# A change to a kernel

A Trainium2 kernel in raw Bass. Each change is traced through the code before it is run; then its result is given, and at the end why.

## The inputs

From the reference program:

~~~python
kernel_name = 'mk_adj_resnorm_d1_adj_1024_13214b'
_drawn_inputs = setup_inputs
def setup_inputs(seed: int = 0):
    np.random.seed(seed)
    _w = jnp.asarray
    def _rec_inputs():
        import jax
        import jax.numpy as jnp
        _gk = jax.random.key(seed)
        x = -0.000125 + 0.9999 * jax.random.normal(jax.random.fold_in(_gk, 1), (16, 1024, 1024), jnp.float32)
        _a = jax.random.bernoulli(jax.random.fold_in(_gk, 2), 0.03125, (16, 1024, 1024))
        _a = jnp.logical_or(_a, jnp.swapaxes(_a, -1, -2))
        _a = jnp.logical_or(_a, jnp.eye(1024, dtype=bool))
        _af = _a.astype(jnp.float32)
        _af = _af * jax.random.uniform(jax.random.fold_in(_gk, 3), (16, 1024, 1024), jnp.float32, 0.05, 0.999994)
        adj = _af
        return x, adj
    x, adj = _rec_inputs()
    def _L0_gnn_setup():
        import jax, jax.numpy as jnp
        import numpy as np
        B, N, H, E = (64, 512, 1024, 4)
        BN_EPS = 1e-05
        key = jax.random.key(seed)
        ks = jax.random.split(key, 6)
        x = jax.random.normal(ks[0], (B, N, H), dtype=jnp.float32)
        adj = jax.random.uniform(ks[1], (B, N, N), dtype=jnp.float32)
        stdv = 1.0 / np.sqrt(H)
        expert_w = jax.random.uniform(ks[2], (E, H, H), minval=-stdv, maxval=stdv, dtype=jnp.float32)
        r_std = 1.0 / np.sqrt(H)
        router_w = jax.random.uniform(ks[3], (H, E), minval=-r_std, maxval=r_std, dtype=jnp.float32)
        router_b = jax.random.uniform(ks[4], (E,), minval=-r_std, maxval=r_std, dtype=jnp.float32)
        bn_gamma = jnp.ones((E, H), dtype=jnp.float32)
        bn_beta = jnp.zeros((E, H), dtype=jnp.float32)
        return {'x': x, 'adj': adj, 'router_w': router_w, 'router_b': router_b, 'expert_w': expert_w, 'bn_gamma': bn_gamma, 'bn_beta': bn_beta}
    _L0_gnn_all = _L0_gnn_setup()
    _L0_gnn_in = {k: v for k, v in _L0_gnn_all.items() if k in ('router_w', 'router_b', 'expert_w', 'bn_gamma', 'bn_beta', )}
    del _L0_gnn_all
    return {
        "x": x,
        "adj": adj,
        "L0_gnn_router_w": _L0_gnn_in["router_w"],
        "L0_gnn_router_b": _L0_gnn_in["router_b"],
        "L0_gnn_expert_w": _L0_gnn_in["expert_w"],
        "L0_gnn_bn_gamma": _L0_gnn_in["bn_gamma"],
        "L0_gnn_bn_beta": _L0_gnn_in["bn_beta"],
    }
def setup_inputs(seed=0):
    import zlib
    import numpy as np
    out = dict(_drawn_inputs(seed))
    spreads = {'L0_gnn_bn_gamma': (1.0, 0.2), 'L0_gnn_bn_beta': (0.0, 0.1)}
    factors = {}
    for name, (base, spread) in spreads.items():
        noise = np.random.default_rng([zlib.crc32(name.encode()), seed]).standard_normal(out[name].shape)
        drawn = base * np.exp(spread * noise) if base else spread * noise
        out[name] = jnp.asarray(drawn.astype(out[name].dtype))
    for name, factor in factors.items():
        out[name] = (out[name] * factor).astype(out[name].dtype)
    return out
~~~

## The kernel

This version passes the check below. Parts that the changes do not touch are left out, as marked.

~~~python
from contextlib import ExitStack
import concourse.bass as bass
from concourse import mybir
F32 = mybir.dt.float32
F32R = mybir.dt.float32r
BF16 = mybir.dt.bfloat16
U32 = mybir.dt.uint32
ALU = mybir.AluOpType
ACT = mybir.ActivationFunctionType
AX_X = mybir.AxisListType.X
P = 128
BANK = 512
BN_EPS = 1e-5
LN_EPS = 1e-5
STEPS = 7
RUNS = 2
ALL = RUNS * STEPS
def graph_layer(nc, x, adj, router_w, router_b, expert_w, bn_gamma, bn_beta, y):
    B, N, H = x.shape
    E = router_w.shape[1]
    K = expert_w.shape[2]
    C = H // P
    HALF = N // 2
    HC = C // 2
    assert N == H == K and C == 8 and E == 4 and HALF == BANK
    SCORES = 8
    GB = 2 * E * C
    QUADRANT = 32
# ... lines 29 to 34 stand in the diff
    outT_blocks = outT.rearrange("b (i c p) (j n) -> b i j p c n", i=2, p=P, j=2)
    outT_units = outT.rearrange("b (c p) (j n) -> b j p c n", p=P, j=2)
    TILES = HALF // P
    x_units = x.rearrange("b (j t p) h -> (b j) p t h", j=2, p=P)
    y_units = y.rearrange("b (j t p) h -> (b j) p t h", j=2, p=P)
    with ExitStack() as whole:
        def sem(name):
            return whole.enter_context(nc.semaphore(name))
        def sb(name, shape, dt=F32):
            return whole.enter_context(nc.sbuf_tensor(name, shape, dt))
        KB = 1024
        at = -(-nc.sbuf_base // 32) * 32
        sb("region", [P, (200 * KB + at - nc.sbuf_base) // 4])
        ADJ, LSRC, ZT, SR, TR, OUT, RAW = (at + n * 32 * KB for n in range(7))
        def place(name, shape, offset, dt=F32):
            return nc.alloc_sbuf_tensor_at(name, shape, dt, offset=offset)
        adjT = place("adjT", [P, C, N], ADJ)
        L = [place(f"l{n}", [P, HC, HALF], LSRC + n * 8 * KB) for n in range(4)]
        zT = place("zT", [P, C, N], ZT)
        out = place("out", [P, C, N], OUT)
        s_hi = [place(f"s_hi{q}", [P, 2, HALF], SR + q * 8 * KB, F32R) for q in range(4)]
        s_lo = [place(f"s_lo{q}", [P, 2, HALF], SR + q * 8 * KB + 4 * KB, F32R) for q in range(4)]
        s_sum = [place(f"s_sum{q}", [P, 2, HALF], SR + q * 8 * KB + 4 * KB) for q in range(4)]
        t_hi = [place(f"t_hi{q}", [P, 2, HALF], TR + q * 8 * KB, F32R) for q in range(4)]
# ... lines 59 to 65 stand in the diff
        out_u = [place(f"out_u{s}", [P, C, HALF], o) for s, o in enumerate(SLOT_AT)]
        x_u = [place(f"x_u{s}", [P, TILES, H], o + 16 * KB) for s, o in enumerate(SLOT_AT)]
        x_last = [place(f"x_last{j}", [P, TILES, H], ADJ + j * 16 * KB) for j in range(2)]
        ones = sb("ones", [P, P])
        ident = sb("ident", [P, P])
        sums = sb("sums", [P, B, C, 3])
        junk = sb("junk", [P, N], BF16)
# ... lines 73 to 79 stand in the diff
        r_b = sb("r_b", [1, SCORES])
        quadrant_sums = sb("quadrant_sums", [P, H // QUADRANT])
        shares = sb("shares", [P, SCORES])
        scores = sb("scores", [1, SCORES])
# ... lines 84 to 88 left out
        ln_stats = place("ln_stats", [P, TILES, 2, 6], RAW)
        ln_var_eps = place("ln_var_eps", [P, TILES], RAW + 256)
        ln_mv = place("ln_mv", [P, TILES, 2], RAW + 320)
        ln_scale = [place(f"ln_scale{i}", [P, TILES], RAW + 384 + 32 * i) for i in range(SLOTS)]
# ... lines 93 to 100 stand in the diff
            return tile[:, chunks, j * HALF:(j + 1) * HALF]
        def part(tile, u):
            return tile[:, 2 * u:2 * u + 2, :]
# ... lines 104 to 113 stand in the diff
        adj_turned = sem("adj_turned")
        combined = sem("combined")
# ... lines 116 to 122 stand in the diff
        out_stored = [sem(f"out_stored{n}") for n in range(4)]
        squared = sem("squared")
        bn_steps, bn_var, bn_inverse, bn_ready = (sem(n) for n in ("bn_steps", "bn_var", "bn_inverse", "bn_ready"))
        out_in = [sem(f"out_in{s}") for s in range(SLOTS)]
        x_in = [sem(f"x_in{s}") for s in range(SLOTS)]
        x_last_in = [sem(f"x_last_in{j}") for j in range(2)]
        y_last_stored = [sem(f"y_last_stored{j}") for j in range(2)]
        y_stored = [sem(f"y_stored{s}") for s in range(SLOTS)]
        relu_done, tile_turned, tile_added, ln_taken, ln_aggregated, ln_var, ln_inverse, ln_ready, y_ready = (
            sem(n) for n in ("relu_done", "tile_turned", "tile_added", "ln_taken", "ln_aggregated", "ln_var",
# ... lines 133 to 137 left out
        def combined_after(b, j, n):
            return b * 32 + (j // STEPS * 16 + n)
        ACT_FIRST, DVE_FIRST = 5, 3
        def act_evac_after(b, run, n):
            return b * 10 + (ACT_FIRST + 5 * run + n)
        def dve_evac_after(b, run, n):
            return b * 6 + (DVE_FIRST + 3 * run + n)
        def l_landed(b, run):
# ... lines 146 to 151 stand in the diff
                def load_adj(tile, src, landed):
# ... lines 153 to 172 stand in the diff
                def load_experts(b):
                    sp.wait_ge(chosen, b + 1)
                    sp.sem_inc(carried, 1)
# ... lines 176 to 183 stand in the diff
                    load_x(n, b + 1)
                with sp.Fori(0, B - 1) as b:
# ... lines 186 to 202 stand in the diff
                def load_out(graph, j, s):
                    sp.dma_start(out_u[s][:], outT_units[graph, j]).then_inc(out_in[s], 16)
                def load_rows(unit, s):
                    sp.dma_start(x_u[s][:], x_units[unit]).then_inc(x_in[s], 16)
                for n in range(4):
                    sp.wait_ge(out_stored[n], 16 * B)
                sp.wait_ge(lo_ready, splits_after(last, ALL - 1, 1))
# ... lines 210 to 212 left out
                sp.wait_ge(pairs_done, pairs_after(last, ALL - 2, 1))
# ... lines 214 to 225 left out
                with sp.Fori(0, UNITS // SLOTS - 1) as i:
                    for s in range(SLOTS):
                        sp.wait_ge(tile_turned, i * (SLOTS * TILES) + (2 + s + 1) * TILES)
                        load_out(i * 3 + (3 + s // 2), s % 2, s)
                        sp.wait_ge(y_stored[s], i * 16 + 16)
                        load_rows(i * SLOTS + (SLOTS + s), s)
            @block.gpsimd
            def _(pool):
                pool.memset(ones[:], 1.0).then_inc(const_ready, 1)
                pool.memset(ident[:], 0.0).then_inc(const_ready, 1)
                pool.wait_ge(const_ready, 2)
# ... lines 237 to 256 stand in the diff
                def inverse(unit, n):
                    pool.wait_ge(ln_var, unit + 1)
                    pool.tensor_tensor(ln_scale[n][:], ln_var_eps[:], minus_half[:, 0, 0:TILES],
                                       ALU.pow).then_inc(ln_inverse, 1)
                for j in range(2):
                    inverse(j, j)
                with pool.Fori(0, UNITS // SLOTS) as i:
                    for s in range(SLOTS):
# ... lines 265 to 273 stand in the diff
                    for t in range(2):
                        for i in range(HC):
                            rows = slice(i * P, (i + 1) * P)
                            for n, (st, mv) in enumerate(((s_hi, t_hi), (s_hi, t_lo), (s_lo, t_hi))):
                                last = pe.matmul(acc[bank_set][:, i, :], st[q][:, t, rows], mv[q][:, t, :],
# ... lines 279 to 284 stand in the diff
                        if s == 0:
                            pe.wait_ge(dve_evac, dve_evac_after(b, run, 0))
                        if s == 1:
                            pe.wait_ge(act_evac, act_evac_after(b, run, 0))
                        if s == 3:
                            pe.wait_ge(dve_evac, dve_evac_after(b, run, 1))
                        if s in (2, 4, 5, 6):
                            pe.wait_ge(act_evac, act_evac_after(b, run, {2: 1, 4: 2, 5: 3, 6: 4}[s]))
                        for u in range(2):
# ... lines 294 to 320 stand in the diff
                    pe.wait_ge(relu_done, unit + 1)
                    for t in range(TILES):
                        pe.wait_ge(tile_added, unit * TILES + (t + 1))
                        for c in range(C):
                            last = pe.transpose(tile_ps[t][:, c * P:(c + 1) * P], rows_of(c, t), ident[:])
                        last.then_inc(tile_turned, 1)
                for j in range(2):
                    turn_unit(j, lambda c, t: out[:, c, j * HALF + t * P:j * HALF + (t + 1) * P])
                with pe.Fori(0, UNITS // SLOTS) as i:
                    for s in range(SLOTS):
# ... lines 331 to 343 stand in the diff
                    act.sem_inc(s, 16)
                def prepare(b, j, u):
                    b, j = b + j // ALL, j % ALL
                    run, s = divmod(j, STEPS)
                    q = (2 * j + u) % 4
                    r = zT if run else adjT
                    if s == 0:
                        act.wait_ge(l_in[0], l_landed(b, run))
                    elif s == 1:
                        act.wait_ge(l_in[1], l_landed(b, run))
# ... lines 354 to 385 left out
                def evacuate(b, j):
                    run, s = divmod(j, STEPS)
                    if s not in (0, 2, 3, 4, 6):
                        return
                    dest = out if run else zT
                    i2, j2 = {0: (0, 0), 2: (1, 0), 3: (1, 1), 4: (0, 1), 6: (0, 1)}[s]
                    if run and s != 6:
                        act.wait_ge(out_stored[2 * i2 + j2], b * 16 + 16)
                    if s == 6:
                        act.wait_ge(dve_evac, dve_evac_after(b, run, 2))
                    act.wait_ge(pairs_done, pairs_after(b, j, 1))
                    if run and s == 6:
                        act.sem_inc(carried, 1)
                        for c in range(HC):
                            last = act.activation(out[:, c, HALF:N], acc[(run + s) % 2][:, c, :], ACT.Copy,
                                                  accum_out=sums_of(b, c, 1))
# ... lines 402 to 439 stand in the diff
                        act.sem_inc(carried, 1)
                    for c in range(C):
                        last = act.activation(unit_out(c), unit_out(c), ACT.Relu,
                                              bias=shift[:, graph, c:c + 1], scale=scale[:, graph, c:c + 1])
                    last.then_inc(relu_done, 1)
                def normalise_and_store(unit, rows, n, dest, stored):
                    act.wait_ge(ln_ready, unit + 1)
                    for t in range(TILES):
                        last = act.activation(rows[:, t, :], rows[:, t, :], ACT.Identity,
# ... lines 449 to 476 left out
            def _(dve):
# ... lines 478 to 483 left out
                def turn_next(b, c):
                    turn(c, adj_raw[c % RAWS], (adj_in[c % RAWS], b * 256 + 64 * (c // RAWS + 2)))
                def prepare(b, j, u):
# ... lines 487 to 490 left out
                    r11, r12, r21, r22 = (quarter(r, i, jj, u) for i in range(2) for jj in range(2))
                    l11, l12, l21, l22 = (part(t, u) for t in L)
                    def combine(dest, a, c, op):
                        dve.tensor_tensor(dest, a, c, op).then_inc(combined, 1)
# ... lines 495 to 502 stand in the diff
                        base = 4 + 5 * u
                        if run == 0 and u == 0:
                            dve.wait_ge(adj_turned, b * C + C)
                        if run == 1 and u == 0:
                            dve.wait_ge(act_evac, act_evac_after(b, 0, 5))
                            dve.wait_ge(dve_evac, dve_evac_after(b, 0, 3))
                        combine(r11, r12, r11, ALU.subtract)
                        dve.wait_ge(combined, combined_after(b, j, 4))
# ... lines 511 to 526 left out
                def add_and_sum(b, first, half, other):
                    for c in range(HC):
                        dest = out[:, first + c, half * HALF:(half + 1) * HALF]
                        last = dve.scalar_tensor_tensor(out=dest, in0=dest, scalar=1.0, in1=other(c), op0=ALU.mult,
                                                        op1=ALU.add, accum_out=sums_of(b, first + c, half))
                    last.then_inc(dve_evac, 1)
                def add_product(b, j):
                    run, s = divmod(j, STEPS)
                    dest = quarter(out if run else zT, 0 if s == 1 else 1, 0)
                    dve.wait_ge(act_evac, act_evac_after(b, run, 1 if s == 1 else 2))
                    dve.wait_ge(pairs_done, pairs_after(b, j, 1))
                    if run:
                        add_and_sum(b, 0 if s == 1 else HC, 0, lambda c: acc[(run + s) % 2][:, c, :])
                    else:
                        dve.tensor_tensor(dest, dest, acc[(run + s) % 2][:], ALU.add).then_inc(dve_evac, 1)
                def add_c22(b, run):
                    tile = out if run else zT
                    dve.wait_ge(act_evac, act_evac_after(b, run, 4))
                    if run:
                        add_and_sum(b, HC, 1, lambda c: out[:, c, HALF:N])
                    else:
                        dve.tensor_tensor(quarter(tile, 1, 1), quarter(tile, 1, 1), quarter(tile, 0, 1),
                                          ALU.add).then_inc(dve_evac, 1)
# ... lines 550 to 556 stand in the diff
                    dve.tensor_reduce(quadrant_sums[:].rearrange("p (a k) -> p a k", a=2),
                                      free.rearrange("p a (k i) -> p a k i", i=QUADRANT), AX_X,
                                      ALU.add).then_inc(router_dve, 1)
                    dve.wait_ge(router_dve, b * 5 + 3)
                    dve.tensor_tensor(weighted, r_w[:].rearrange("p k e -> p e k"),
                                      quadrant_sums[:].unsqueeze(1).to_broadcast([P, SCORES, H // QUADRANT]),
# ... lines 563 to 571 stand in the diff
                    dve.max(best[:], scores[:]).then_inc(router_dve, 1)
                    dve.wait_ge(router_dve, b * 5 + 5)
                    dve.sem_inc(carried, 1)
                    dve.max_index(best_at[:], best[:], scores[:]).then_inc(chosen, 1)
# ... lines 576 to 617 stand in the diff
                    dve.wait_ge(bn_steps, done[0])
# ... lines 619 to 624 stand in the diff
                    then(dve.tensor_reduce(per_count[:], is_expert[:], AX_X, ALU.add))
                    then(dve.tensor_scalar(per_count[:], per_count[:], float(N), 1.0, ALU.mult, ALU.max))
                    then(dve.reciprocal(per_count[:], per_count[:]))
                def batch_norm_factors(n):
                    chunks = PARTS[n]
                    dve.wait_ge(squared, (B - 1) * C + (n + 1) * HC + 1)
                    dve.wait_ge(act_evac, act_evac_after(B - 1, 1, 5))
                    products = bn_scratch[:, 0:E * B * HC]
                    by_expert = products.rearrange("p (e b c) -> p e b c", e=E, b=B)
                    of_graph = is_expert[:].unsqueeze(3).to_broadcast([P, E, B, HC])
                    count_of = per_count[:].unsqueeze(2).to_broadcast([P, E, HC])
                    then(dve.tensor_tensor(sums[:, :, chunks, 0], sums[:, :, chunks, 0], sums[:, :, chunks, 1], ALU.add))
                    for m, moment in ((0, mean), (2, var)):
                        total = sums[:, :, chunks, m]
                        then(dve.tensor_tensor(by_expert, total.unsqueeze(1).to_broadcast([P, E, B, HC]),
                                               of_graph, ALU.mult))
                        then(dve.tensor_reduce(moment[:], by_expert.rearrange("p e b c -> p e c b"), AX_X, ALU.add))
                        then(dve.tensor_tensor(moment[:], moment[:], count_of, ALU.mult))
                    then(dve.tensor_tensor(mean_sq[:], mean[:], mean[:], ALU.mult))
                    then(dve.tensor_tensor(var[:], var[:], mean_sq[:], ALU.subtract))
                    dve.tensor_scalar(var[:], var[:], BN_EPS, None, ALU.add).then_inc(bn_var, 1)
                    dve.wait_ge(bn_inverse, n + 1)
                    then(dve.tensor_tensor(var[:], var[:], gamma_beta[:, 0, :, chunks], ALU.mult))
                    then(dve.tensor_tensor(mean[:], mean[:], var[:], ALU.mult))
                    then(dve.tensor_tensor(mean[:], gamma_beta[:, 1, :, chunks], mean[:], ALU.subtract))
                    by_graph = products.rearrange("p (b c e) -> p b c e", e=E, b=B)
                    expert_of = is_expert[:].rearrange("p e b -> p b e").unsqueeze(2).to_broadcast([P, B, HC, E])
                    for table, own in ((var, scale), (mean, shift)):
                        then(dve.tensor_tensor(by_graph, expert_of,
                                               table[:].rearrange("p e c -> p c e").unsqueeze(1).to_broadcast([P, B, HC, E]),
# ... lines 655 to 667 stand in the diff
                    for t in range(TILES):
                        dve.wait_ge(tile_turned, unit * TILES + (t + 1))
                        dve.tensor_tensor(rows[:, t, :], rows[:, t, :], tile_ps[t], ALU.add).then_inc(tile_added, 1)
                        dve.wait_ge(tile_added, unit * TILES + (TILES + t + 1))
                        for half in range(2):
                            last = dve.bn_stats(ln_stats[:, t, half, :], rows[:, t, half * BANK:(half + 1) * BANK])
                        last.then_inc(ln_taken, 1)
                    dve.wait_ge(ln_taken, unit * TILES + TILES)
                    dve.sem_inc(carried, 1)
                    for t in range(TILES):
                        last = dve.bn_aggr(ln_mv[:, t, :], ln_stats[:, t].rearrange("p a s -> p (a s)"))
# ... lines 679 to 703 left out
~~~

## The check

Each version is built for the chip and then run in the instruction-level simulator with its race detector on. The run must end, and the outputs must be finite and agree with the reference within bounds. A version can fail by a data race, a semaphore race, a deadlock, NaN or inf, wrong values, a read of memory that it has not written, or a refusal by the build. The simulator fills memory that was never written with NaN and refuses most reads of bytes that still belong to an earlier tile. The race detector takes semaphore waits and drains, with what follows from them, as order. Queue order serves between TensorE's matmuls and transposes, except in the row-tile case below; on another engine it does not order a compute instruction's write after an earlier compute instruction's read, whatever the distance. It also counts as data races, when nothing orders them, two engines on one PSUM bank and 32-partition quadrant, reads included; two matmuls from different row tiles of one tiling mode into one bank and quadrant; and two Pool instructions in which different Q7 cores both read or both write the same 16 partitions, the cores being counted from each operand's start partition. A wait on an engine's compute instruction covers its earlier compute instructions. Most reads of SBUF or PSUM bytes last written under another tensor's name are refused, padding included.

## Change 1, to the kernel above

~~~diff
--- before.py
+++ after.py
@@ -29,6 +29,7 @@
     QUADS = P // QUADRANT
     RAWS = 2
     adj_blocks = adj.rearrange("b (c i r) (j m) -> b c j r i m", i=QUADS, r=QUADRANT, j=QUADS)
+    x_rows = x.rearrange("b (c p) (i h) -> b c p i h", p=P, i=2)
     x_blocks = x.rearrange("b (j c r) (i h) -> b i j r c h", j=QUADS, r=QUADRANT, i=2)
     w_blocks = expert_w.rearrange("e (j t p) (i k) -> e i j p t k", j=2, p=P, i=2)
     outT = nc.dram_tensor("outT_scratch", (B, K, N), F32, kind="Internal").ap()
@@ -59,7 +60,7 @@
         t_lo = [place(f"t_lo{q}", [P, 2, HALF], TR + q * 8 * KB + 4 * KB, F32R) for q in range(4)]
         t_sum = [place(f"t_sum{q}", [P, 2, HALF], TR + q * 8 * KB + 4 * KB) for q in range(4)]
         adj_raw = [place(f"adj_raw{i}", [P, QUADS, N // QUADS], RAW + i * 4 * KB) for i in range(RAWS)]
-        adj_first = [place(f"adj_first{i}", [P, QUADS, N // QUADS], OUT + i * 4 * KB) for i in range(C - RAWS)]
+        adj_first = [place(f"adj_first{i}", [P, QUADS, N // QUADS], ZT + i * 4 * KB) for i in range(C - RAWS)]
         bn_scratch = place("bn_scratch", [P, 2 * KB], RAW)
         SLOT_AT = (LSRC, ZT, SR, TR, ADJ, OUT)
         SLOTS = len(SLOT_AT)
@@ -73,7 +74,7 @@
         scale, shift = sb("scale", [P, B, C]), sb("shift", [P, B, C])
         choice = sb("choice", [1, B])
         choice_all = sb("choice_all", [P, B])
-        gb_rows = place("gb_rows", [GB, P], ZT)
+        gb_rows = place("gb_rows", [GB, P], RAW)
         gamma_beta = sb("gamma_beta", [P, 2, E, C])
         minus_half = sb("minus_half", [P, E, HC])
         r_w = sb("r_w", [P, H // QUADRANT, SCORES])
@@ -93,8 +94,9 @@
         ln_shift = [place(f"ln_shift{i}", [P, TILES], RAW + 640 + 32 * i) for i in range(SLOTS)]
         acc = [whole.enter_context(nc.psum_tensor(f"acc{i}", [P, HC, BANK], F32)) for i in range(2)]
         tile_ps = [acc[t // 2][:, 2 * (t % 2):2 * (t % 2) + 2, :].rearrange("p a b -> p (a b)") for t in range(4)]
-        p_scores = acc[1][0:1, HC - 1, 0:SCORES]
-        p_gb = acc[1][:, 0, 0:GB]
+        p_first_scores = acc[1][0:1, HC - 1, 0:SCORES]
+        p_scores = acc[0][0:1, HC - 1, 0:SCORES]
+        p_gb = acc[0][:, 0, 0:GB]
         p_choice = acc[0][:, HC - 1, 0:B]
         def quarter(tile, i, j, u=None):
             chunks = slice(i * HC, (i + 1) * HC) if u is None else slice(i * HC + 2 * u, i * HC + 2 * u + 2)
@@ -104,10 +106,10 @@
         def sums_of(b, c, k):
             return sums[:, bass.ds(b, 1), c, k:k + 1].rearrange("p a b -> p (a b)")
         L11, L12, L21, L22 = L
-        xs = quarter(zT, 0, 1)
+        xs = quarter(out, 0, 1)
         const_ready = sem("const_ready")
         carried = sem("carried")
-        gb_in, gb_turned, router_in = sem("gb_in"), sem("gb_turned"), sem("router_in")
+        gb_in, router_in = sem("gb_in"), sem("router_in")
         l_in = [sem(f"l_in{n}") for n in range(4)]
         adj_in = [sem(f"adj_in{n}") for n in range(RAWS)]
         adj_first_in = [sem(f"adj_first_in{n}") for n in range(C - RAWS)]
@@ -116,7 +118,7 @@
         hi_ready, lo_ready = sem("hi_ready"), sem("lo_ready")
         pairs_done = sem("pairs_done")
         act_evac, dve_evac = sem("act_evac"), sem("dve_evac")
-        x_added = sem("x_added")
+        x_summed, x_sums_joined = sem("x_summed"), sem("x_sums_joined")
         shares_ready, scored, router_dve = sem("shares_ready"), sem("scored"), sem("router_dve")
         scores_read, chosen, choice_noted, choice_spread = (sem(n) for n in (
             "scores_read", "chosen", "choice_noted", "choice_spread"))
@@ -146,6 +148,11 @@
             return b * 80 + (64 if run == 0 else 80)
         PARTS = [slice(HC, C), slice(0, HC)]
         UNITS = 2 * (B - 1)
+        def load_x_block(queue, n, b):
+            i, half = n // 2, n % 2
+            for j in range(QUADS):
+                queue.dma_start(L[n][j * QUADRANT:(j + 1) * QUADRANT],
+                                x_blocks[b, i, j][:, half * HC:(half + 1) * HC, :]).then_inc(l_in[n], 16)
         with nc.Block() as block:
             @block.sync
             def _(sp):
@@ -153,20 +160,15 @@
                     for j in range(QUADS):
                         sp.dma_start(tile[j * QUADRANT:(j + 1) * QUADRANT], src[j]).then_inc(landed, 16)
                 def load_x(n, b):
-                    i, half = n // 2, n % 2
-                    for j in range(QUADS):
-                        sp.dma_start(L[n][j * QUADRANT:(j + 1) * QUADRANT],
-                                     x_blocks[b, i, j][:, half * HC:(half + 1) * HC, :]).then_inc(l_in[n], 16)
+                    load_x_block(sp, n, b)
                 for c in range(RAWS):
                     load_adj(adj_raw[c], adj_blocks[0, c], adj_in[c])
-                for c in range(RAWS, HC):
+                for c in range(RAWS, C):
                     load_adj(adj_first[c - RAWS], adj_blocks[0, c], adj_first_in[c - RAWS])
-                load_x(0, 0)
-                load_x(1, 0)
-                for c in range(HC, C):
-                    load_adj(adj_first[c - RAWS], adj_blocks[0, c], adj_first_in[c - RAWS])
-                load_x(2, 0)
-                load_x(3, 0)
+                for j in range(QUADS):
+                    sp.dma_start(r_w[j * QUADRANT:(j + 1) * QUADRANT, :, 0:E],
+                                 router_w.rearrange("(k r) e -> r k e", r=QUADRANT)).then_inc(router_in, 16)
+                sp.dma_start(r_b[:, 0:E], router_b.rearrange("(a e) -> a e", a=1)).then_inc(router_in, 16)
                 def load_next_adj(b, c):
                     sp.wait_ge(adj_turned, b * C + (C + c - 1))
                     load_adj(adj_raw[c % RAWS], adj_blocks[b + 1, c], adj_in[c % RAWS])
@@ -176,8 +178,6 @@
                     e = sp.value_load(best_at[0:1, 0:1], min_val=0, max_val=E - 1)
                     for n, step in ((0, 3), (2, 4), (3, 5), (1, 6)):
                         sp.wait_ge(lo_ready, splits_after(b, step, 1))
-                        if n == 2:
-                            sp.wait_ge(x_added, b * 6 + 6)
                         sp.dma_start(L[n][:], w_blocks[e, n // 2, n % 2]).then_inc(l_in[n], 16)
                 def load_next_x(b, n, step):
                     sp.wait_ge(lo_ready, splits_after(b, STEPS + step, 1))
@@ -186,17 +186,21 @@
                     for c in range(RAWS):
                         load_next_adj(b, c)
                     load_experts(b)
-                    for c in (2, 3, 4):
-                        load_next_adj(b, c)
                     load_next_x(b, 0, 3)
+                    load_next_adj(b, 2)
+                    load_next_adj(b, 3)
+                    load_next_x(b, 2, 4)
+                    load_next_adj(b, 4)
                     load_next_adj(b, 5)
-                    load_next_x(b, 2, 4)
+                    load_next_x(b, 3, 5)
                     load_next_adj(b, 6)
-                    load_next_x(b, 3, 5)
                     load_next_adj(b, 7)
                     load_next_x(b, 1, 6)
                 last = B - 1
                 load_experts(last)
+                for n, table in enumerate((bn_gamma, bn_beta)):
+                    sp.dma_start(gb_rows[n * E * C:(n + 1) * E * C, :],
+                                 table.rearrange("e (c p) -> (e c) p", p=P)).then_inc(gb_in, 16)
                 sp.wait_ge(lo_ready, splits_after(last, 6, 1))
                 for j in range(2):
                     sp.dma_start(x_last[j][:], x_units[2 * last + j]).then_inc(x_last_in[j], 16)
@@ -237,20 +241,23 @@
                 pool.affine_select(out=ident[:], in_=ident[:], compare_op=ALU.not_equal, fill=1.0, base=0,
                                    pattern=[[-1, P]], channel_multiplier=1).then_inc(const_ready, 1)
                 pool.memset(minus_half[:], -0.5).then_inc(const_ready, 1)
-                with pool.Fori(0, B) as b:
-                    pool.wait_ge(l_in[0], l_landed(b, 0))
-                    pool.wait_ge(l_in[1], l_landed(b, 0))
-                    for u in range(2):
-                        pool.tensor_tensor(part(xs, u), part(L11, u), part(L12, u), ALU.add).then_inc(x_added, 1)
-                    pool.wait_ge(x_added, b * 6 + 2)
-                    pool.tensor_tensor(part(xs, 0), part(xs, 0), part(xs, 1), ALU.add).then_inc(x_added, 1)
-                    pool.wait_ge(x_added, b * 6 + 3)
-                    pool.tensor_tensor(xs[:, 0, :], xs[:, 0, :], xs[:, 1, :], ALU.add).then_inc(x_added, 1)
-                    pool.wait_ge(combined, combined_after(b, 0, 4))
-                    pool.wait_ge(x_added, b * 6 + 4)
-                    pool.tensor_tensor(xs[:, 1:3, :], part(L21, 0), part(L21, 1), ALU.add).then_inc(x_added, 1)
-                    pool.wait_ge(x_added, b * 6 + 5)
-                    pool.tensor_tensor(xs[:, 1, :], xs[:, 1, :], xs[:, 2, :], ALU.add).then_inc(x_added, 1)
+                def sum_rows(b, c, into, landed):
+                    if landed is not None:
+                        pool.wait_ge(x_summed, landed)
+                        pool.sem_inc(carried, 1)
+                        pool.dma_start(into, x_rows[b, c], accum_op=ALU.add).then_inc(x_summed, 16)
+                    else:
+                        pool.dma_start(into, x_rows[b, c]).then_inc(x_summed, 16)
+                pool.wait_ge(l_in[0], 64)
+                for c in range(C):
+                    sum_rows(0, c, xs[:, 2 * (c % 2):2 * (c % 2) + 2, :], c // 2 * 32 if c > 1 else None)
+                with pool.Fori(0, B - 1) as b:
+                    pool.wait_ge(shares_ready, b + 1)
+                    pool.wait_ge(out_stored[1], b * 16 + 16)
+                    pool.wait_ge(squared, b * C + 1)
+                    pool.sem_inc(carried, 1)
+                    for c in range(C):
+                        sum_rows(b + 1, c, xs[:, 0:2, :], b * 128 + (128 + 16 * c) if c else None)
                 for n in range(len(PARTS)):
                     pool.wait_ge(bn_var, n + 1)
                     pool.tensor_tensor(var[:], var[:], minus_half[:], ALU.pow).then_inc(bn_inverse, 1)
@@ -265,9 +272,6 @@
                         inverse(i * SLOTS + (2 + s), s)
             @block.tensor
             def _(pe):
-                pe.wait_ge(const_ready, 3)
-                pe.wait_ge(gb_in, 32)
-                pe.transpose(p_gb, gb_rows[:], ident[0:GB, 0:GB]).then_inc(gb_turned, 1)
                 def pair(bank_set, step, u):
                     q = (2 * step + u) % 4
                     first, close = step % STEPS in (0, 1, 3) and u == 0, u == 1
@@ -279,6 +283,8 @@
                                                  start=(first and t == 0 and n == 0),
                                                  stop=(close and t == 1 and n == 2), skip_group_check=True)
                     last.then_inc(pairs_done, 1)
+                def no_more(s, u):
+                    pass
                 def run_of(b, run, before_pair):
                     for s in range(STEPS):
                         bank_set = (run + s) % 2
@@ -294,27 +300,30 @@
                             before_pair(s, u)
                             pe.wait_ge(lo_ready, splits_after(b, run * STEPS + s, u))
                             pair(bank_set, run * STEPS + s, u)
-                def graph(b, spread):
-                    def score(s, u):
-                        if (s, u) == (2, 1):
-                            pe.wait_ge(shares_ready, b + 1)
-                            pe.wait_ge(dve_evac, dve_evac_after(b, 0, 1))
-                            pe.matmul(p_scores, ones[:, 0:1], shares[:], start=True, stop=True).then_inc(scored, 1)
-                        if (s, u) == (3, 0):
-                            pe.wait_ge(scores_read, b + 1)
-                    def spread_choice(s, u):
-                        if spread and (s, u) == (2, 1):
-                            pe.wait_ge(choice_noted, B + 1)
-                            pe.wait_ge(dve_evac, dve_evac_after(b, 1, 1))
-                            pe.matmul(p_choice, ones[0:1, :], choice[:], start=True, stop=True).then_inc(choice_spread, 1)
-                        if spread and (s, u) == (3, 0):
-                            pe.wait_ge(bn_steps, 2)
-                    run_of(b, 0, score)
-                    run_of(b, 1, spread_choice)
-                pe.wait_ge(bn_steps, 1)
+                def score(b, run, of, place):
+                    def between(s, u):
+                        if (s, u) == (4, 1):
+                            pe.wait_ge(shares_ready, of + 1)
+                            pe.wait_ge(act_evac, act_evac_after(b, run, 3))
+                            pe.matmul(place, ones[:, 0:1], shares[:], start=True, stop=True).then_inc(scored, 1)
+                        if (s, u) == (5, 0):
+                            pe.wait_ge(scores_read, of + 1)
+                    return between
+                def spread_choice(s, u):
+                    if (s, u) == (2, 1):
+                        pe.wait_ge(choice_noted, B + 1)
+                        pe.wait_ge(gb_in, 32)
+                        pe.wait_ge(dve_evac, dve_evac_after(B - 1, 1, 1))
+                        pe.matmul(p_choice, ones[0:1, :], choice[:], start=True, stop=True)
+                        pe.transpose(p_gb, gb_rows[:], ident[0:GB, 0:GB]).then_inc(choice_spread, 1)
+                    if (s, u) == (3, 0):
+                        pe.wait_ge(bn_steps, 2)
+                pe.wait_ge(const_ready, 3)
+                run_of(0, 0, score(0, 0, 0, p_first_scores))
                 with pe.Fori(0, B - 1) as b:
-                    graph(b, False)
-                graph(B - 1, True)
+                    run_of(b, 1, score(b, 1, b + 1, p_scores))
+                    run_of(b + 1, 0, no_more)
+                run_of(B - 1, 1, spread_choice)
                 pe.wait_ge(act_evac, act_evac_after(B, 0, 0))
                 pe.wait_ge(dve_evac, dve_evac_after(B, 0, 0))
                 def turn_unit(unit, rows_of):
@@ -331,13 +340,8 @@
                         turn_unit(i * SLOTS + (2 + s), lambda c, t: out_u[s][:, c, t * P:(t + 1) * P])
             @block.scalar
             def _(act):
-                for n, table in enumerate((bn_gamma, bn_beta)):
-                    act.dma_start(gb_rows[n * E * C:(n + 1) * E * C, :],
-                                  table.rearrange("e (c p) -> (e c) p", p=P)).then_inc(gb_in, 16)
-                for j in range(QUADS):
-                    act.dma_start(r_w[j * QUADRANT:(j + 1) * QUADRANT, :, 0:E],
-                                  router_w.rearrange("(k r) e -> r k e", r=QUADRANT)).then_inc(router_in, 16)
-                act.dma_start(r_b[:, 0:E], router_b.rearrange("(a e) -> a e", a=1)).then_inc(router_in, 16)
+                for n in range(4):
+                    load_x_block(act, n, 0)
                 act.sem_inc(act_evac, ACT_FIRST)
                 act.sem_inc(squared, 1)
                 for s in out_stored:
@@ -402,38 +406,56 @@
                         last.then_inc(act_evac, 1)
                         return
                     act.activation(quarter(dest, i2, j2), acc[(run + s) % 2][:], ACT.Copy).then_inc(act_evac, 1)
-                def take_squares(b, half):
-                    for n in range(HC):
-                        c = half * HC + n
-                        act.wait_ge(squared, b * C + ((1 - half) * HC + n + 1))
-                        act.sem_inc(carried, 1)
-                        act.activation(junk[:], out[:, c, :], ACT.Square,
-                                       accum_out=sums_of(b, c, 2)).then_inc(squared, 1)
-                def step(b, j, more, store):
+                def square(b, n):
+                    act.wait_ge(squared, b * C + (n + 1))
+                    act.sem_inc(carried, 1)
+                    c = (n + HC) % C
+                    act.activation(junk[:], out[:, c, :], ACT.Square, accum_out=sums_of(b, c, 2)).then_inc(squared, 1)
+                def store(b, half):
+                    for j2 in range(2):
+                        n = 2 * half + j2
+                        act.dma_start(outT_blocks[b, half, j2], quarter(out, half, j2)).then_inc(out_stored[n], 16)
+                def step(b, j):
                     evacuate(b, j)
-                    if more or j + 2 < ALL:
-                        prepare(b, j + 2, 1)
-                    if more or j + 3 < ALL:
-                        prepare(b, j + 3, 0)
+                    prepare(b, j + 2, 1)
+                    if j == ALL - 1:
+                        act.wait_ge(dve_evac, dve_evac_after(b, 1, 3))
+                        square(b, 0)
+                    elif j < 3 and not isinstance(b, int):
+                        square(b - 1, 2 * j + 2)
+                    prepare(b, j + 3, 0)
                     if j == STEPS + 5:
                         act.wait_ge(dve_evac, dve_evac_after(b, 1, 3))
-                        if store:
-                            for j2 in (1, 0):
-                                act.dma_start(outT_blocks[b, 1, j2], quarter(out, 1, j2)).then_inc(out_stored[2 + j2], 16)
-                        take_squares(b, 1)
-                    if j == STEPS + 6:
+                        store(b, 1)
+                    if j == ALL - 1:
+                        square(b, 1)
                         act.wait_ge(act_evac, act_evac_after(b, 1, 5))
-                        if store:
-                            for j2 in (0, 1):
-                                act.dma_start(outT_blocks[b, 0, j2], quarter(out, 0, j2)).then_inc(out_stored[j2], 16)
-                        take_squares(b, 0)
+                        store(b, 0)
+                    elif j < 3 and not isinstance(b, int):
+                        square(b - 1, 2 * j + 3)
                 for j, u in ((0, 0), (0, 1), (1, 0), (1, 1), (2, 0)):
                     prepare(0, j, u)
+                for j in range(STEPS):
+                    step(0, j)
                 with act.Fori(0, B - 1) as b:
-                    for j in range(ALL):
-                        step(b, j, True, True)
-                for j in range(ALL):
-                    step(B - 1, j, False, False)
+                    for j in range(STEPS, ALL):
+                        step(b, j)
+                    for j in range(STEPS):
+                        step(b + 1, j)
+                last = B - 1
+                for j in range(STEPS, ALL):
+                    evacuate(last, j)
+                    if j + 2 < ALL:
+                        prepare(last, j + 2, 1)
+                    if j + 3 < ALL:
+                        prepare(last, j + 3, 0)
+                    if j == STEPS + 5:
+                        act.wait_ge(dve_evac, dve_evac_after(last, 1, 3))
+                        for n in range(HC):
+                            square(last, n)
+                act.wait_ge(act_evac, act_evac_after(last, 1, 5))
+                for n in range(HC, C):
+                    square(last, n)
                 def relu(unit_out, graph, landed=None):
                     if landed is not None:
                         act.wait_ge(*landed)
@@ -495,8 +517,6 @@
                     if s == 1:
                         dve.wait_ge(l_in[2], l_landed(b, run))
                         dve.wait_ge(l_in[3], l_landed(b, run))
-                        if run == 0 and u == 0:
-                            dve.wait_ge(x_added, b * 6 + 2)
                         combine(l11, l11, l21, ALU.subtract)
                         combine(l21, l21, l22, ALU.add)
                     if s == 2:
@@ -550,7 +570,10 @@
                 def share_out(b):
                     two, free = xs[:, 0:2, :], xs[:, 2:4, :]
                     weighted = xs[:, 0, 0:SCORES * (H // QUADRANT)].rearrange("p (e k) -> p e k", e=SCORES)
-                    dve.wait_ge(x_added, b * 6 + 6)
+                    dve.wait_ge(x_summed, b * 128 + 128)
+                    if isinstance(b, int):
+                        dve.tensor_tensor(two, two, free, ALU.add).then_inc(x_sums_joined, 1)
+                        dve.wait_ge(x_sums_joined, 1)
                     dve.transpose(free.rearrange("p a (k i) -> p a k i", i=QUADRANT),
                                   two.rearrange("p a (k i) -> p a k i", i=QUADRANT)).then_inc(router_dve, 1)
                     dve.wait_ge(router_dve, b * 5 + 2)
@@ -563,9 +586,9 @@
                                       ALU.mult).then_inc(router_dve, 1)
                     dve.wait_ge(router_dve, b * 5 + 4)
                     dve.tensor_reduce(shares[:], weighted, AX_X, ALU.add).then_inc(shares_ready, 1)
-                def choose(b):
+                def choose(b, place):
                     dve.wait_ge(scored, b + 1)
-                    dve.scalar_tensor_tensor(out=scores[:], in0=p_scores, scalar=1.0 / N, in1=r_b[:],
+                    dve.scalar_tensor_tensor(out=scores[:], in0=place, scalar=1.0 / N, in1=r_b[:],
                                              op0=ALU.mult, op1=ALU.add).then_inc(scores_read, 1)
                     dve.wait_ge(scores_read, b + 1)
                     dve.sem_inc(carried, 1)
@@ -576,42 +599,49 @@
                     dve.wait_ge(chosen, b + 1)
                     dve.tensor_copy(choice[0:1, bass.ds(b, 1)], best_at[0:1, 0:1]).then_inc(choice_noted, 1)
                     dve.sem_inc(router_dve, 1)
-                def step(b, j, more):
+                def step(b, j):
+                    turning = STEPS < j < STEPS + 5
                     if j % STEPS in (1, 5):
                         add_product(b, j)
-                    if more or j + 2 < ALL:
-                        prepare(b, j + 2, 1)
+                    prepare(b, j + 2, 1)
+                    if turning:
+                        turn_next(b, 2 * (j - STEPS - 1))
                     if j % STEPS == 4:
                         add_c22(b, j // STEPS)
-                    if more or j + 3 < ALL:
-                        prepare(b, j + 3, 0)
-                    if j == 0:
-                        share_out(b)
-                    if j == 1:
-                        choose(b)
-                    if more and 5 <= j < 5 + C:
-                        turn_next(b, j - 5)
+                    prepare(b, j + 3, 0)
+                    if turning:
+                        turn_next(b, 2 * (j - STEPS - 1) + 1)
+                    if j == STEPS + 2:
+                        share_out(b + 1)
+                    if j == STEPS + 3:
+                        choose(b + 1, p_scores)
                 for c in range(HC):
                     turn(c, adj_raw[c] if c < RAWS else adj_first[c - RAWS],
                          (adj_in[c], 64) if c < RAWS else (adj_first_in[c - RAWS], 64))
                 prepare(0, 0, 0)
                 prepare(0, 0, 1)
-                dve.wait_ge(gb_turned, 1)
-                dve.tensor_copy(gamma_beta[:].rearrange("p g e c -> p (g e c)"), p_gb).then_inc(bn_steps, 1)
                 for c in range(HC, C):
                     turn(c, adj_first[c - RAWS], (adj_first_in[c - RAWS], 64))
                 prepare(0, 1, 0)
                 prepare(0, 1, 1)
-                dve.wait_ge(router_in, (QUADS + 1) * 16)
-                for e in range(E, SCORES):
-                    dve.tensor_copy(r_w[:, :, e:e + 1], r_w[:, :, E - 1:E])
-                    last = dve.tensor_copy(r_b[:, e:e + 1], r_b[:, E - 1:E])
-                last.then_inc(router_dve, 1)
                 prepare(0, 2, 0)
+                for j in range(STEPS):
+                    step(0, j)
+                    if j == 2:
+                        dve.wait_ge(router_in, (QUADS + 1) * 16)
+                        for e in range(E, SCORES):
+                            dve.tensor_copy(r_w[:, :, e:e + 1], r_w[:, :, E - 1:E])
+                            last = dve.tensor_copy(r_b[:, e:e + 1], r_b[:, E - 1:E])
+                        last.then_inc(router_dve, 1)
+                        share_out(0)
+                    if j == 3:
+                        choose(0, p_first_scores)
                 with dve.Fori(0, B - 1) as b:
-                    for j in range(ALL):
-                        step(b, j, True)
-                done = [1]
+                    for j in range(STEPS, ALL):
+                        step(b, j)
+                    for j in range(STEPS):
+                        step(b + 1, j)
+                done = [0]
                 def then(instruction):
                     done[0] += 1
                     instruction.then_inc(bn_steps, 1)
@@ -619,6 +649,7 @@
                 def experts_of_graphs():
                     dve.wait_ge(choice_spread, 1)
                     then(dve.tensor_copy(choice_all[:], p_choice))
+                    then(dve.tensor_copy(gamma_beta[:].rearrange("p g e c -> p (g e c)"), p_gb))
                     for e in range(E):
                         last = dve.tensor_scalar(is_expert[:, e, :], choice_all[:], float(e), None, ALU.is_equal)
                     then(last)
@@ -655,13 +686,19 @@
                                                ALU.mult))
                         then(dve.tensor_reduce(own[:, :, chunks], by_graph, AX_X, ALU.add))
                     dve.sem_inc(bn_ready, 1)
-                for j in range(ALL):
-                    step(B - 1, j, False)
+                for j in range(STEPS, ALL):
+                    if j % STEPS in (1, 5):
+                        add_product(B - 1, j)
+                    if j + 2 < ALL:
+                        prepare(B - 1, j + 2, 1)
+                    if j % STEPS == 4:
+                        add_c22(B - 1, 1)
+                    if j + 3 < ALL:
+                        prepare(B - 1, j + 3, 0)
                     if j == STEPS + 1:
                         experts_of_graphs()
-                    if j == ALL - 1:
-                        batch_norm_factors(0)
-                        batch_norm_factors(1)
+                batch_norm_factors(0)
+                batch_norm_factors(1)
                 dve.sem_inc(tile_added, TILES)
                 def add_and_measure(unit, rows, landed, n):
                     dve.wait_ge(*landed)
~~~

### Trace

1. The diff, hunk by hunk.
   - `x_rows` is a new view of x.
   - `adj_first` moves from OUT to ZT, and `gb_rows` moves from ZT to RAW.
   - `p_first_scores` is in acc[1] bank 3; `p_scores`, `p_gb` and `p_choice` are in acc[0].
   - `xs` becomes the (0,1) quarter of `out`.
   - Semaphores `x_summed` and `x_sums_joined` replace `x_added`. `gb_turned` is gone.
   - `load_x_block` is shared. Graph 0's x goes to ACT, and the router and gamma/beta loads go to SP.
   - SP's loop reorders its loads and drops the `x_added` wait.
   - Pool sums x rows by accumulating DMAs.
   - PE moves the score matmul from (2,1) to (4,1) and re-cuts its loop at the run boundary.
   - ACT spreads the squares over later steps, and its loop is re-cut.
   - DVE moves `share_out`/`choose` one graph ahead and changes the `bn_steps` count.

2. Does `adj_first` in ZT get overwritten too early? Six tiles of 4 KB fill ZT to 24 KB. `adj_first[2]`, used for c=4, lies under zT chunk 2. ACT's `evacuate(0, 0)` writes zT chunks 0..3, columns 0..511, while DVE turns c=4..7 after `prepare(0, 0, 1)`. ACT first runs `prepare` for (1,0), (1,1) and (2,0). Step 2 uses right-operand combinations, and DVE issues them behind `dve.wait_ge(adj_turned, b * C + C)`. ACT's waits inside its `prepare` are in lines left out, so this is closed only as likely.

3. `gb_rows` at RAW overlaps `adj_raw[0]`. SP loads it after `load_experts(last)`, whose waits on `lo_ready` for graph B-1 follow the turning of that graph's adjacency. PE waits `gb_in` 32 before the transpose. `bn_scratch`, at the same place, is written after `dve.wait_ge(choice_spread, 1)`. Closed.

4. Pool's first graph. c=0 and c=1 write different halves of `xs` plainly. c=2 and c=3 wait 32, c=4 and c=5 wait 64, and c=6 and c=7 wait 96. Each wait equals the full count of everything issued before the pair, so no partial count meets it. The Trainium skill says an accumulating DMA must wait for the earlier DMA's semaphore, and also that accumulation belongs to GpSimd's queue; both hold. DVE waits 128. In the loop at b=0, c=1 waits 144 and c=7 waits 240; at b=1, c=1 waits 272. Each is the exact full total. Closed.

5. Is `xs` free in `out`? At loop trip b, Pool waits `shares_ready` b+1 (the old sum is read), `out_stored[1]` b*16+16 (graph b-1 is stored; the initial 16 serves b=0) and `squared` b*8+1 (all squares of graph b-1). Run 1 of graph b writes quarter (0,1) at s=4, after `pairs_done` of (4,1). PE put `pe.wait_ge(shares_ready, of + 1)` with of=b+1 before that pair, so DVE's reads come first. Closed.

6. Deadlock around the score, first graph. DVE calls `share_out(0)` at j=2 after `prepare(0, 5, 0)`, and `choose` at j=3 after `prepare(0, 6, 0)`. The latter needs slot 0, freed by pair (4,0). PE issues (4,0), then waits `act_evac` for count 3 (s=0, 2, 3) and issues the score. None of those waits depends on `choose`. In the loop, squares 2..7 of graph b-1 end at ACT step 2 of graph b, long before DVE step STEPS+2 needs the sums. No cycle appears.

7. The score matmul's bank. In graph 0, run 0, `bank_set = (run + s) % 2`, so s=0,2,4,6 use acc[0] and s=1,3,5 use acc[1]. At (4,1) the score goes to `p_first_scores = acc[1][0:1, HC - 1, 0:SCORES]` with `start=True`. The wait on `act_evac_after(b, run, 3)` covers the copy of s=3 out of acc[1]. Race-wise this is ordered, and (5,0) waits `scores_read`. Is acc[1]'s content dead at that point, though?

8. The group flag decides: `first, close = step % STEPS in (0, 1, 3) and u == 0, u == 1`. Only steps 0, 1 and 3 start. Step 5 does not, so it adds onto what step 3 left in acc[1]. The output sums agree with this:
   - s=2 (added onto s=0 in acc[0]) goes to quarter (1,0).
   - s=3 goes to (1,1).
   - s=4 (added onto acc[0]) goes to (0,1).
   - `add_c22` adds (0,1) to (1,1).
   - s=5 is added by DVE into (1,0).

   This is Winograd's form, in which C21 needs both the step 3 product and the step 5 product. Step 3's partial sum is therefore still live in acc[1] at (4,1).

9. The old place was safe. At (2,1) of run 0, acc[1] held only s=1, already added out by DVE, and the next user, step 3, starts afresh. At (4,1) the next user is step 5, which does not.

10. By the Trainium skill's PSUM page, a starting matmul clears the written-bits of the whole 2 KiB bank over each quadrant it writes. Here that is acc[1] bank 3, partitions 0..31, all 512 columns. The score then sets bits for columns 0..7 of that quadrant and overwrites partition 0 there.
    - Step 5's first matmul into `acc[1][:, 3, :]` overwrites columns 8..511 on partitions 0..31, so step 3's product is lost.
    - On columns 0..7 it adds; partition 0 adds onto the scores instead of the product.

    The result is finite but wrong for 32 x 512 elements less a few, in zT chunk 7, columns 0..511.

11. Later graphs. `score(b, 1, b + 1, p_scores)` runs in run 1. At s=4 `bank_set` is 1, the score goes to acc[0] bank 3, and step 5 has (1+5)%2 = 0, again without a start. So `out` chunk 7 loses the same part for each graph 0..B-2. Graph 0 is damaged in both runs.

12. `spread_choice` at (2,1) of the last run 1 writes acc[0] banks 3 and 0. Step 1's result is already taken (`dve_evac` index 1). The next user is step 3, (1+3)%2 = 0, which starts and waits `bn_steps` 2, the copies of `p_choice` and `p_gb`. This one closes, and the contrast confirms step 8.

13. Squares. Graph b-1's eight squares run two at ALL-1 and six in steps 0..2, chained on `squared` from b*8+1. `out` is next written in run 1, after PE pairs that depend on later ACT splits, so `pairs_done` orders ACT's later write. Stores of half 0 wait `act_evac` 5, and those of half 1 wait `dve_evac` 3. Closed.

14. Weighing. No race, cycle or illegal operand was found; step 2 leaves a small doubt in unseen lines. The certain fault is the score matmul's `start=True` inside the live accumulation of steps 3 and 5, on every schedule. It raises no ordering error, since TensorE order and the semaphores cover it. Lost products of full size in 32 rows per graph reach the batch norm sums and the output. The forecast is that the run ends with finite but wrong values.

Verdict before the run: it gives wrong values (chance of passing: 3 in 100).

### Result

The version failed with a data race.

~~~text
RaceCondition: Single-core race (core 0)
READ(minus_half) without proper synchronization with prior op WRITE(minus_half) which is Pool instruction #9, but this READ is only synchronized with Pool instructions through #8.
Prior Instruction I-616 :  PL Memset out=[dt.float32@minus_half_set:[[16, 128], [1, 16]]] mode=Const constant=3204448256  update:S[const_ready]++1
Current Instruction I-730 :  PL TensorTensor wait:S[bn_var]>=1 out=[dt.float32@var_set:[[16, 128], [1, 16]]] in=[dt.float32@var_set:[[16, 128], [1, 16]], dt.float32@minus_half_set:[[16, 128], [1, 16]]] op=AluOpType.pow  update:S[bn_inverse]++1
~~~

## Trying a fix

The READ of `minus_half` is I-730, Pool's first `ALU.pow` on `var`. It waits `bn_var` 1 and is thereby ordered only after Pool instructions through #8. The WRITE is #9, `pool.memset(minus_half[:], -0.5)`, whose increment brings `const_ready` to 4. PE waits only 3, and Pool's queue order is not taken as order. The change removed the `x_added` waits on Pool's later adds, which had covered the memset. A wait for 4 ahead of the pow loop supplies the order and also serves `inverse`. Steps 8 to 11 found a second fault that this stop hides: the score's `start=True` at (4,1). Its bank is dead at (2,1), between steps 1 and 3, so score, `share_out` and `choose` move two steps earlier, still one graph ahead.

~~~diff
--- before.py
+++ after.py
@@ -259,4 +259,5 @@
                     for c in range(C):
                         sum_rows(b + 1, c, xs[:, 0:2, :], b * 128 + (128 + 16 * c) if c else None)
+                pool.wait_ge(const_ready, 4)
                 for n in range(len(PARTS)):
                     pool.wait_ge(bn_var, n + 1)
@@ -303,9 +304,9 @@
                 def score(b, run, of, place):
                     def between(s, u):
-                        if (s, u) == (4, 1):
+                        if (s, u) == (2, 1):
                             pe.wait_ge(shares_ready, of + 1)
-                            pe.wait_ge(act_evac, act_evac_after(b, run, 3))
+                            pe.wait_ge(dve_evac, dve_evac_after(b, run, 1))
                             pe.matmul(place, ones[:, 0:1], shares[:], start=True, stop=True).then_inc(scored, 1)
-                        if (s, u) == (5, 0):
+                        if (s, u) == (3, 0):
                             pe.wait_ge(scores_read, of + 1)
                     return between
@@ -612,7 +613,7 @@
                     if turning:
                         turn_next(b, 2 * (j - STEPS - 1) + 1)
-                    if j == STEPS + 2:
+                    if j == STEPS:
                         share_out(b + 1)
-                    if j == STEPS + 3:
+                    if j == STEPS + 1:
                         choose(b + 1, p_scores)
                 for c in range(HC):
@@ -628,5 +629,5 @@
                 for j in range(STEPS):
                     step(0, j)
-                    if j == 2:
+                    if j == 0:
                         dve.wait_ge(router_in, (QUADS + 1) * 16)
                         for e in range(E, SCORES):
@@ -635,5 +636,5 @@
                         last.then_inc(router_dve, 1)
                         share_out(0)
-                    if j == 3:
+                    if j == 1:
                         choose(0, p_first_scores)
                 with dve.Fori(0, B - 1) as b:
~~~

Four Pool increments reach `const_ready` 4, so the memset precedes both pow uses. At (2,1) `dve_evac` 1 frees the score's bank, and step 3 starts it afresh after `scores_read`. The new risk is a cycle. Before `choose`, DVE prepares at most (4,0) of the run, whose slot pair (2,0) frees, and PE issues that pair before the score. Pool's sums need only squares through step 2. Unseen lines and the untested tail leave some doubt. Chance of passing: 83 in 100.

The patched version passed the check.

The pass confirms that the patched version's added order is enough under the check; it was not run on a chip. The wait cures the race. The move of the score was not run alone, so no run shows that it was needed. It gives up two steps of slack for the row sums. The forecast's "need only squares through step 2" is too narrow: Pool's block also waits `shares_ready` and `out_stored[1]`.

## Why change 1 failed

The rule comes from the check's description: a wait on an engine's compute instruction covers its earlier compute instructions. Before the change, waits such as `pool.wait_ge(x_added, b * 6 + 2)` brought that cover to Pool's setup writes. The completion of a DMA that increments `x_summed` brings no such cover for a Pool compute instruction.

On a chip this pair looks harmless. Both operands of `minus_half` have the same start and span 128 partitions. The GPSIMD page says each core starts its next instruction after finishing its own share, and warns only about partitions that a different core wrote. Not run.

The trace in hindsight. Step 4 went through Pool's changed block but stopped before `var[:], minus_half[:], ALU.pow`. No step listed the orders that left with the `x_added` waits. Step 14's "No race, cycle or illegal operand was found" assumed that untouched instructions kept their protection, and its forecast that the run would end was wrong. Counting `const_ready` increments (four) against its printed waits (2 and 3), with the `x_added` waits gone, would have shown the gap.

Step 13 has two slips that do not bear on the race. `square(b, n)` waits `b * C + (n + 1)`, so the chain of graph b-1 starts at (b-1)*8+1, and b*8+1 is the count after its eighth square. Also, Pool's row sums, which wait for that count, write the (0,1) quarter of `out` before run 1's evacuations do.

Steps 7 to 11 hold by the code and the PSUM page. The race stopped the failing version first, so the wrong values they predict were not seen in a run. The patched version lacks this fault too: its score sits at (2,1), behind `pe.wait_ge(dve_evac, dve_evac_after(b, run, 1))`, and step 3 next starts that bank afresh.

To carry over. When a change removes waits on an engine's instructions, as by turning those instructions into DMAs, list the waits that vanish. For each earlier instruction that they had covered, check that another order remains before the later accesses that conflict with it, even where those are unchanged.
